# A change to a kernel

A Trainium2 kernel in raw Bass. Each change is traced through the code before it is run; then its result is given, and at the end why.

## The inputs

The reference program's inputs, by name, type and shape:

~~~text
L0_attn_x: float32 [4, 256, 256]
L0_attn_Wq: float32 [256, 256]
L0_attn_Wkv_down: float32 [64, 256]
L0_attn_Wk_up: float32 [256, 64]
L0_attn_Wv_up: float32 [256, 64]
L0_attn_Wo: float32 [256, 256]
L0_ffn_w_fc: float32 [1024, 256]
L0_ffn_w_proj: float32 [256, 1024]
~~~

## The kernel

This version passes the check below. Parts that the changes do not touch are left out, as marked.

~~~python
import concourse.bass as bass
from concourse import mybir
from contextlib import ExitStack
B, T, C, L, H, F = 4, 256, 256, 64, 16, 1024
HD = C // H
P = 128
WINDOW, SINK = 64, 4
TT_ = T // P
CC = C // P
FC = F // P
G = 4
NT = H // G
# ... lines 13 to 21 left out
def layer_kernel(nc, x, wq, wkv, wku, wvu, wo, wfc, wproj, c_idf, c_idb, c_mask0, c_mask1,
# ... lines 23 to 29 left out
    with ctx:
        def sb(name, shape, dt):
            return ctx.enter_context(nc.sbuf_tensor(name, shape, dt))
        def sem(name):
            return ctx.enter_context(nc.semaphore(name))
# ... lines 35 to 53 left out
        wpr_r = sb("wpr_r", [P, CC, F], fp32)
# ... lines 55 to 59 left out
        signs = sb("signs", [P, 2, FC * C], fp16)
        tern2 = sb("tern2", [P, CC * F], fp16)
# ... lines 62 to 65 left out
        tsum = sb("tsum", [P, CC], fp32)
# ... lines 67 to 73 left out
        pthr = sb("pthr", [P, 2], fp32)
# ... lines 75 to 98 left out
        lat = sb("lat", [P, T], fp16)
# ... lines 100 to 102 left out
        KH = sb("KH", [P, NT, T], fp16)
        KL = sb("KL", [P, NT, T], fp16)
# ... lines 105 to 125 left out
        gl = sb("gl", [P, 2, TT_, F], fp32)
# ... lines 127 to 131 left out
        gh = sb("gh", [P, TT_, F], fp16)
        glo = sb("glo", [P, TT_, F], fp16)
        ghT = sb("ghT", [P, TT_, FC, P], fp16)
# ... lines 135 to 137 left out
        acc = ctx.enter_context(nc.psum_tensor("acc", [P, 512], fp32))
# ... lines 139 to 148 left out
        w_tr = sem("w_tr"); w_ev = sem("w_ev"); w_lo = sem("w_lo"); w_sq = sem("w_sq"); w_sqtot = sem("w_sqtot")
# ... lines 150 to 155 left out
        lath_ok = stage("lath_ok", 2); latl_ok = stage("latl_ok", 2); qh_ok = stage("qh_ok", 1); q_ok = stage("q_ok", 1)
# ... lines 157 to 167 left out
        pr = stage("pr", TT_); ffn_ok = stage("ffn_ok", TT_)
        fcT_ok = sem("fcT_ok"); prT_ok = sem("prT_ok"); sparks = sem("sparks"); last_xa = sem("last_xa"); mm_last = sem("mm_last"); last_ok = sem("last_ok"); last_out = sem("last_out")
        att_ok = stage("att_ok", 1); xa_ok = stage("xa_ok", 1); o_ok = stage("o_ok", 1)
        def wait(eng, st, b, k=None):
            s, per = st
            v = b * per + (per if k is None else k)
            if v > 0:
                eng.wait_ge(s, v)
        def lat_bank(f):
            return slot("lat", f)[:, 0, 0:T] if f > 1 else aux[:, 0:T]
        x_v = x.rearrange("b (i p) c -> b p i c", p=P)
        out_v = out.rearrange("b (i p) c -> b p i c", p=P)
        def projection_slots(f):
            return [("f_q", f, 0, [(q_ok, f, 1)]), ("f_k", f, 0, [(kl_ok, f, 1)]),
                    ("f_v", f, 0, [(v_ok, f, 1), (vs_ok, f, 1), (red1s, f, 1)])]
        def maxima_slot(f, r):
            return [("f_p1", f, r, [(red1, f, r + 1)])]
        def score_slots(b, rounds):
            return [("p2", b, r, [(ex, b, r + 1)]) for r in rounds]
        def fc_slot(a, i):
            return [("fc", a, i, [(gelu, a, i + 1)])]
        ORDER = [("f_tr", 0, 0, [])] + projection_slots(0)
        for r in range(4):
# ... lines 191 to 203 stand in the diff
                ORDER += fc_slot(f, 0) + fc_slot(f, 1) if f == B - 1 else []
            else:
                ORDER += [("F2", b, 0, [])]
        AT = {(name, b, i): n for n, (name, b, i, _) in enumerate(ORDER)}
        def slot(name, b, i=0):
            return ring[(AT[(name, b, i)] + 2) % 3]
        block = ctx.enter_context(nc.Block())
        @block.sync
        def _(sp):
# ... lines 213 to 218 left out
            for dst, src in ((gmask, c_gmask), (vsmask, c_vsmask), (idb, c_idb), (mask0, c_mask0),
                             (mask1, c_mask1), (msink, c_msink)):
                view = dst[:].bitcast(mybir.dt.uint16) if dst.dtype == bf16 else dst[:]
                sp.dma_start(view, src).then_inc(ld_front, 16)
            sp.dma_start(wpr_r[:], wproj.rearrange("(c p) k -> p c k", p=P)).then_inc(ld_wp, 16)
            for dst, src in ((mov, c_mov), (bias, c_bias), (vsones, c_vsones)):
                view = dst[:].bitcast(mybir.dt.uint16) if dst.dtype == bf16 else dst[:]
                sp.dma_start(view, src).then_inc(ld_const, 16)
            def rows_turned(n):
                wait(sp, mm_q, n - 3)
                wait(sp, fc, n - 3)
                for ok, src, dst in ((xh_ok, xh, xhT), (xl_ok, xl, xlT)):
                    wait(sp, ok, n - 1)
                    sp.dma_start_transpose(dst[:, n % 3].rearrange("p i c n -> p (i c) n"), flat(src)).then_inc(xT_ok[0], 16)
            def hidden_high_turned(b, i):
                wait(sp, pr, b - 1, i + 1)
                wait(sp, gh_ok, b, i + 1)
                sp.dma_start_transpose(ghT[:, i], gh[:, i, :]).then_inc(gT_ok[i][0], 16)
# ... lines 237 to 240 left out
                sp.wait_ge(w_tern, 1)
                sp.dma_start_transpose(fcT[:].rearrange("p k c n -> p (k c) n"), tern[:, 0]).then_inc(fcT_ok, 16)
            def second_turned():
                sp.wait_ge(w_tern, 1 + CC)
                sp.dma_start_transpose(prT[:].rearrange("p c k n -> p (c k) n"), tern[:, 1]).then_inc(prT_ok, 16)
            for b in range(B):
# ... lines 247 to 258 stand in the diff
                    for i in range(TT_):
                        hidden_high_turned(b, i)
                        hidden_low_turned(b, i)
                wait(sp, xa_ok, b - 1)
                sp.dma_start(xres[:], x_v[b]).then_inc(ld_res[0], 16)
                if b:
# ... lines 265 to 272 left out
        def _(pool):
# ... lines 274 to 281 left out
            def norms(k, part):
# ... lines 283 to 285 left out
                nc.gpsimd.tensor_tensor(root[:, part], sq[:, part], rsq[:, part], ALU.mult).then_inc(roots, 1)
# ... lines 287 to 291 left out
            def second_row_factor(n):
                wait(pool, rstd1, n)
                nc.gpsimd.tensor_tensor(vr[:], mv1[:, :, 1], rs1[:], ALU.mult).then_inc(row2[0], 1)
                wait(pool, row2, n, 1)
                nc.gpsimd.tensor_tensor(vn[:], vr[:], rs1[:], ALU.mult).then_inc(row2[0], 1)
# ... lines 297 to 301 left out
            def first_scale(f):
# ... lines 303 to 305 left out
                nc.gpsimd.tensor_scalar(a1[:, f % 2, :], rs2[:, f % 2, :], gam[:, 0:1], None, ALU.mult).then_inc(a1_ok[0], 1)
            def second_scale(b):
# ... lines 308 to 312 left out
                wait(pool, ffn_ok, b - 1)
                if b == 0:
                    pool.wait_ge(means, 4)
                nc.gpsimd.tensor_scalar(a2[:], rsh[:], gam2[:, 0:1], None, ALU.mult).then_inc(a2_ok[0], 1)
            def residual(b):
                wait(pool, ffn_ok, b)
# ... lines 319 to 346 left out
        def _(act):
# ... lines 348 to 350 left out
            for n, w in enumerate((wq_r, wkv_r, wku_r, wvu_r, wo_r)):
# ... lines 352 to 356 left out
                nc.scalar.activation(junk[0:rows, n, 0:a * k].rearrange("p (a k) -> p a k", a=a), once, ACT.Square, accum_out=wsq[0:rows, n, 0:1]).then_inc(w_sq, 1)
# ... lines 358 to 377 left out
            def weight_signs(n):
                act.wait_ge((ld_wf, ld_wp)[n], 16)
                nc.scalar.activation(signs[:, n], flat((wfc_r, wpr_r)[n]), ACT.Sign).then_inc(w_sign[n], 1)
            def weight_magnitudes(n):
                act.wait_ge(w_sign[n], 1)
                k = FC * C // N_SUM
                w = flat((wfc_r, wpr_r)[n])
                for c in range(N_SUM):
                    nc.scalar.activation(w[:, c * k:(c + 1) * k], w[:, c * k:(c + 1) * k], ACT.Abs,
                                         accum_out=wsum[:, n, c:c + 1]).then_inc(w_abs[n], 1)
            def hidden(b, i):
# ... lines 389 to 393 left out
                nc.scalar.activation(gl[:, b % 2, i, :], flat(slot("fc", b, i)), ACT.Gelu, scale=a1[:, b % 2, i:i + 1]).then_inc(gelu[0], 1)
            def first_rows_high():
                act.wait_ge(tr_x, 1)
                nc.scalar.activation(xhT[:, 0], slot("f_tr", 0)[:, 0, :].rearrange("p (i c n) -> p i c n", i=TT_, c=CC), ACT.Copy).then_inc(xh_0, 1)
            def rows_high(n):
                wait(act, xn_ok, n)
                wait(act, xT_ok, n - 2)
                nc.scalar.activation(xh[:], xn[:], ACT.Copy).then_inc(xh_ok[0], 1)
            def hidden_high(b, i):
                wait(act, gelu, b, i + 1)
                if b == 0:
                    act.wait_ge(means, 2)
                wait(act, gT_ok[i], b - 1)
                nc.scalar.activation(gh[:, i, :], gl[:, b % 2, i, :], ACT.Copy, scale=gam_r[:, 0:1]).then_inc(gh_ok[0], 1)
# ... lines 408 to 411 left out
            def exponentials(b, r):
                tp, gp = divmod(r, 2)
                wait(act, s2, b, r + 1)
                if r == 0:
                    wait(act, pv, b - 1)
                nc.scalar.activation(E[:, 2 * gp:2 * gp + 2, 2 * tp:2 * tp + 2, :].rearrange("p g t q -> p g (t q)"), slot("p2", b, r)[:],
                                     ACT.Exp, scale=un[:, 0:1]).then_inc(ex[0], 1)
            def latents_high(f):
                wait(act, mm_lat, f)
                wait(act, mm_v, f - 1)
                nc.scalar.activation(lat[:], lat_bank(f), ACT.Copy).then_inc(lath_ok[0], 1)
                nc.scalar.activation(latS[:], lat_bank(f)[:, 0:SINK].unsqueeze(1).to_broadcast([P, H, SINK]),
                                     ACT.Copy).then_inc(lath_ok[0], 1)
            def queries_high(f):
                wait(act, mm_q, f)
                wait(act, q_ok, f - 2)
                nc.scalar.activation(flat(QH[:, f % 2]), slot("f_q", f)[:, 0, :], ACT.Copy).then_inc(qh_ok[0], 1)
            def keys_high(f):
                wait(act, mm_k, f)
                wait(act, s2, f - 1)
                nc.scalar.activation(flat(KH), flat(slot("f_k", f)), ACT.Copy, scale=KV_SCALE).then_inc(kh_ok[0], 1)
            def values_moved(f):
                wait(act, mm_v, f)
                wait(act, pv, f - 2)
                nc.scalar.activation(V[:, f % 2].rearrange("p j m s d -> p (j m) s d")[:, :, 0:3:2, :], flat(slot("f_v", f))[:, 0:3 * C]
                                     .rearrange("p (m s d) -> p m s d", s=2, d=HD), ACT.Copy, scale=KV_SCALE).then_inc(v_ok[0], 1)
            def attended_high(b, c):
                wait(act, y_ok, b, c + 1)
                if c == 0:
# ... lines 441 to 451 stand in the diff
                wait(act, o_ok, b - 1)
                nc.scalar.activation(att[:], acc[:].rearrange("p (i c) -> p i c", i=TT_), ACT.Copy, scale=un[:, 1:2]).then_inc(att_ok[0], 1)
            def table_ahead(b, function):
                done = 2 * b + (function == ACT.Exp)
                if done:
                    act.wait_ge(sparks, done)
# ... lines 458 to 465 left out
            queries_high(0)
            keys_high(0)
            values_moved(0)
            weight_signs(0)
            weight_magnitudes(0)
            weight_signs(1)
            weight_magnitudes(1)
            for b in range(B):
                f, a = b + 1, b - 1
                if b + 2 < B:
# ... lines 476 to 499 stand in the diff
                    if b == 0:
# ... lines 501 to 507 stand in the diff
                    hidden(b, 0)
                    attended_high(b, 1)
                    hidden_high(b, 0)
                    hidden(b, 1)
                    hidden_high(b, 1)
                    if f == B - 1:
# ... lines 514 to 520 left out
        def _(dve):
            pro = [0]
            def did_pro(ins):
                pro[0] += 1
                ins.then_inc(dve_pro, 1)
            def settle_pro():
                dve.wait_ge(dve_pro, pro[0])
            def squared_norms(k, part):
                dve.wait_ge(w_sqtot, k + 1)
                nc.vector.tensor_scalar(sq[:, part], acc[:, 0:10].rearrange("p (a c) -> p a c", a=5)[:, part, 0], LEAST, None, ALU.max).then_inc(bounds, 1)
            def scale_factors(k, part):
                dve.wait_ge(rsqs, k + 1)
                nc.vector.tensor_scalar(sc[:, part], rsq[:, part], NORM, None, ALU.mult).then_inc(scales, 1)
            def undo_factors():
                dve.wait_ge(roots, 2)
                did_pro(nc.vector.tensor_scalar(rr[:, 0:1], root[:, 0:1], root[:, 2:3], 1.0 / (NORM ** 2 * HD ** 0.5), ALU.mult, ALU.mult))
                did_pro(nc.vector.tensor_scalar(rr[:, 1:2], root[:, 4:5], root[:, 3:4], NORM ** -2, ALU.mult, ALU.mult))
                settle_pro()
                nc.vector.tensor_scalar(un[:], rr[:], root[:, 1:2], 1.0 / (NORM * KV_SCALE), ALU.mult, ALU.mult).then_inc(undo, 1)
            def low(ev, k, lo, src, hi):
                dve.wait_ge(w_ev, ev)
                nc.vector.scalar_tensor_tensor(out=lo, in0=src, scalar=sc[0:src.shape[0], k:k + 1], in1=hi,
                                               op0=ALU.mult, op1=ALU.subtract).then_inc(w_lo, 1)
# ... lines 544 to 558 left out
            def weight_means(n):
                at = slice(n, n + 1)
                dve.wait_ge(w_tot, n + 1)
                did_pro(nc.vector.tensor_reduce(out=gsum[:, at], in_=acc[:, n * N_SUM:(n + 1) * N_SUM], axis=AX.X, op=ALU.add))
                settle_pro()
                nc.vector.tensor_scalar(gam[:, at], gsum[:, at], 1.0 / (F * C), None, ALU.mult).then_inc(means, 1)
                did_pro(nc.vector.tensor_scalar(thr[:, at], gsum[:, at], 1.0 / (F * C), FFN_EPS, ALU.mult, ALU.add))
                if n == 0:
                    did_pro(nc.vector.tensor_scalar(gam_c[:], gsum[:, 0:1], 1.0 / (F * C), LEAST ** 3, ALU.mult, ALU.max))
                settle_pro()
                nc.vector.tensor_scalar(pthr[:, at], thr[:, at], 0.5, None, ALU.mult).then_inc(w_thr, 1)
                dve.wait_ge(means, 2 * n + 1)
                if n == 0:
                    nc.vector.reciprocal(gam_r[:], gam_c[:]).then_inc(means, 1)
                else:
                    nc.vector.tensor_scalar(gam2[:], gam[:, 0:1], gam[:, 1:2], None, ALU.mult).then_inc(means, 1)
            def first_ternary():
                dve.wait_ge(w_abs[0], N_SUM)
# ... lines 577 to 589 stand in the diff
                for c in range(CC):
                    nc.vector.tensor_scalar(tern[:, 1, c * F:(c + 1) * F], tern2[:, c * F:(c + 1) * F], tmean[:, c:c + 1], None,
                                            ALU.subtract).then_inc(w_tern, 1)
            def row_stats(n):
                wait(dve, ld_x, n)
                for i in range(TT_):
                    nc.vector.bn_stats(st1[:, i, :], xin[:, i, :]).then_inc(st1_ok[0], 1)
                wait(dve, st1_ok, n)
                wait(dve, row2, n - 1)
                for i in range(TT_):
                    nc.vector.bn_aggr(mv1[:, i, :], st1[:, i, :]).then_inc(var1[0], 1)
            def row_norm(n):
                wait(dve, rstd1, n)
                wait(dve, var1, n)
                if n:
                    dve.wait_ge(tr_x, 1)
                wait(dve, xh_ok, n - 2)
                wait(dve, xl_ok, n - 2)
                for i in range(TT_):
                    nc.vector.tensor_scalar(xn[:, i, :], xin[:, i, :], mv1[:, i, 0:1], rs1[:, i:i + 1],
                                            ALU.subtract, ALU.mult).then_inc(xn_ok[0], 1)
            def first_rows_low():
                dve.wait_ge(xh_0, 1)
                nc.vector.tensor_tensor(xlT[:, 0], slot("f_tr", 0)[:, 0, :].rearrange("p (i c n) -> p i c n", i=TT_, c=CC), xhT[:, 0], ALU.subtract).then_inc(xl_0, 1)
            def rows_low(n):
                wait(dve, xn_ok, n)
                wait(dve, xh_ok, n - 1)
                wait(dve, xT_ok, n - 2)
                nc.vector.tensor_tensor(xl[:], xn[:], xh[:], ALU.subtract).then_inc(xl_ok[0], 1)
            def latents_low(f):
                wait(dve, lath_ok, f)
                nc.vector.tensor_tensor(lat[L:P], lat_bank(f)[L:P], lat[L:P], ALU.subtract).then_inc(latl_ok[0], 1)
                nc.vector.tensor_tensor(latS[L:P], lat_bank(f)[L:P, 0:SINK].unsqueeze(1).to_broadcast([L, H, SINK]), latS[L:P], ALU.subtract).then_inc(latl_ok[0], 1)
            def queries(f):
                wait(dve, qh_ok, f)
                nc.vector.tensor_tensor(flat(QL[:, f % 2]), slot("f_q", f)[:, 0, :], flat(QH[:, f % 2]), ALU.subtract).then_inc(q_ok[0], 1)
            def keys_low(f):
                wait(dve, kh_ok, f)
                nc.vector.scalar_tensor_tensor(out=flat(KL), in0=flat(slot("f_k", f)), scalar=KV_SCALE,
                                               in1=flat(KH), op0=ALU.mult, op1=ALU.subtract).then_inc(kl_ok[0], 1)
            def sink_keys(f, low_half):
                st, done = (kl_ok, bdl_ok) if low_half else (kh_ok, bdh_ok)
                wait(dve, st, f)
                src = KL if low_half else KH
                for u in range(2):
                    o = (BDL if low_half else BDH)[:, u, 2 * u * SINK:]
                    o = bass.AP(o.tensor, o.offset, [o.ap[0], [SINK, 2], [NT * SINK, G], [1, SINK]])
                    nc.vector.tensor_tensor(o, src[:, 2 * u:2 * u + 2, 0:SINK].unsqueeze(2).to_broadcast([P, 2, G, SINK]),
                                            gmask[:].unsqueeze(1).unsqueeze(3).to_broadcast([P, 2, G, SINK]), ALU.mult).then_inc(done[0], 1)
            def sink_values(f):
                wait(dve, v_ok, f)
                wait(dve, pv, f - 1, 1)
                nc.vector.scalar_tensor_tensor(out=vs[:], in0=slot("f_v", f)[:, 1, C:C + P].rearrange("p (h d) -> p h d", d=HD), scalar=KV_SCALE,
                                               in1=vsmask[:].unsqueeze(2).to_broadcast([P, H // 2, HD]), op0=ALU.mult, op1=ALU.mult).then_inc(vs_ok[0], 1)
            def sink_row_maxima(f):
                wait(dve, v_ok, f)
                nc.vector.tensor_reduce(out=flat(smx), in_=slot("f_v", f)[:, 1, 512 - TT_ * H * SINK:512].rearrange("p (h s) -> p h s", s=SINK),
                                        axis=AX.X, op=ALU.max).then_inc(red1s[0], 1)
            def maxima(f, r):
                wait(dve, s1, f, r + 1)
                i, gp = divmod(r, 2)
                nc.vector.tensor_reduce(out=mx[:, i, 8 * gp:8 * gp + 8], in_=slot("f_p1", f, r)[:].rearrange("p a (t k) -> p (a t) k", t=NT),
                                        axis=AX.X, op=ALU.max).then_inc(red1[0], 1)
            def row_maxima(f):
# ... lines 654 to 658 left out
                nc.vector.tensor_scalar(mhl[:, :, 0, :], mm[:], -1.0, None, ALU.mult).then_inc(m_ok[0], 1)
                wait(dve, m_ok, f, 1)
                nc.vector.scalar_tensor_tensor(out=mhl[:, :, 1, :], in0=mm[:], scalar=-1.0, in1=mhl[:, :, 0, :],
                                               op0=ALU.mult, op1=ALU.subtract).then_inc(m_ok[0], 1)
# ... lines 663 to 666 left out
            def hidden_stats(b, i):
                wait(dve, gelu, b, i + 1)
                for j in range(2):
                    nc.vector.bn_stats(sth[:, i, j, :], gl[:, b % 2, i, 512 * j:512 * j + 512]).then_inc(sth_ok[0], 1)
                wait(dve, sth_ok, b, 2 * i + 2)
                if i == 0:
                    wait(dve, a2_ok, b - 1)
                nc.vector.bn_aggr(mvh[:, i, :], flat(sth[:, i])).then_inc(varh[0], 1)
            def hidden_low(b, i):
                wait(dve, gh_ok, b, i + 1)
                wait(dve, gT_ok[i], b - 1)
                nc.vector.scalar_tensor_tensor(out=glo[:, i, :], in0=gl[:, b % 2, i, :], scalar=gam_r[:, 0:1],
                                               in1=gh[:, i, :], op0=ALU.mult, op1=ALU.subtract).then_inc(glo_ok[0], 1)
            def normalised(b, c):
                wait(dve, pv, b, c + 1)
                o = (acc, aux)[c]
# ... lines 683 to 687 left out
                nc.vector.tensor_tensor(y[:, c, :], o[:, 0:T], rden[:, c, :], ALU.mult).then_inc(y_ok[0], 1)
# ... lines 689 to 693 left out
            def last_sum(b, i):
                wait(dve, pr, b, i + 1)
# ... lines 696 to 698 left out
                nc.vector.scalar_tensor_tensor(out=xff[:, i, :], in0=slot("F2", b)[:, i, 0:C], scalar=a2[:, i:i + 1],
                                               in1=xres[:, i, :], op0=ALU.mult, op1=ALU.add).then_inc(last_xa, 1)
            def last_result(b, i):
# ... lines 702 to 704 left out
                nc.vector.scalar_tensor_tensor(out=ob[:, i, :], in0=(aux, acc)[i][:, 0:C], scalar=un[:, 1:2],
                                               in1=xff[:, i, :], op0=ALU.mult, op1=ALU.add).then_inc(last_ok, 1)
            row_stats(0)
            squared_norms(0, UPPER)
            row_norm(0)
            scale_factors(0, UPPER)
            squared_norms(1, LOWER)
            down_weights_low()
            first_rows_low()
            scale_factors(1, LOWER)
            query_weights_low()
            key_weights_low()
# ... lines 717 to 725 stand in the diff
            sink_values(0)
            sink_row_maxima(0)
# ... lines 728 to 754 stand in the diff
                    first_ternary()
# ... lines 756 to 769 stand in the diff
                    maxima(f, 0)
                    maxima(f, 1)
                    normalised(b, 1)
                    attended_low(b, 0)
                    attended_low(b, 1)
                    maxima(f, 2)
# ... lines 776 to 781 stand in the diff
                    hidden_low(b, 1)
                    normalised(b, 0)
                    normalised(b, 1)
                    attended_low(b, 0)
                    attended_low(b, 1)
                    for i in range(TT_):
                        last_sum(b, i)
                    for i in range(TT_):
# ... lines 790 to 796 stand in the diff
                n = taken[0]
                taken[0] += 1
                assert ORDER[n][:3] == (name, b, i), (ORDER[n][:3], name, b, i)
                if n >= 3:
                    for st, at, k in ORDER[n - 3][3]:
                        wait(pe, st, at, k)
                    if n == 3:
                        pe.wait_ge(xl_0, 1)
                    if n == 4:
                        pe.wait_ge(w_lo, N_LO)
                return ring[(n + 2) % 3]
            def kept_busy(n, bank):
                pe.wait_ge(ones_ok, 1)
                for _ in range(n):
                    nc.tensor.matmul(bank[:, 0:P], ones[:], ones[:], start=True, stop=True)
# ... lines 812 to 833 left out
            def weight_norms(k, part):
# ... lines 835 to 837 left out
                nc.tensor.matmul(acc[:, 2 * part.start:2 * part.stop], ones[:], flat(wsq[:, part]), start=True, stop=True).then_inc(w_sqtot, 1)
            def weight_totals(n):
                pe.wait_ge(w_abs[n], N_SUM)
                pe.wait_ge(bounds, 2)
                if n:
                    pe.wait_ge(w_thr, n)
                nc.tensor.matmul(acc[:, n * N_SUM:(n + 1) * N_SUM], ones[:], wsum[:, n, :], start=True, stop=True).then_inc(w_tot, 1)
            def transposed_rows():
                s = take("f_tr", 0)
# ... lines 847 to 851 left out
            def latents(f):
                if f == 0:
                    pe.wait_ge(xh_0, 1)
                    pe.wait_ge(xl_0, 1)
                    pe.wait_ge(w_lo, 2)
                wait(pe, xT_ok, f - 1)
                if f == 1:
                    wait(pe, exs, 0)
                o = take("lat", f)[:, 0, 0:T] if f > 1 else aux[:, 0:T]
                for n, (x_half, w_half) in enumerate(HALVES):
                    for c in range(CC):
                        last = nc.tensor.matmul(o.rearrange("p (i n) -> p i n", i=TT_), wkvT[:, w_half, c].rearrange("p d l -> p (d l)"), (xhT, xlT)[x_half][:, f % 3, :, c, :],
                                                start=(n == 0 and c == 0), stop=(n == 2 and c == CC - 1))
                last.then_inc(mm_lat[0], 1)
            def q_products(f):
                if f == 0:
                    pe.wait_ge(w_ev, 2)
                s = take("f_q", f)
                for u in range(2):
                    for n, (x_half, w_half) in enumerate(((0, 0), (1, 0), (0, 1))):
                        if f == 0 and u == 0 and w_half:
                            pe.wait_ge(w_lo, 3)
                        for c in range(CC):
                            last = nc.tensor.matmul(s[:, 0, u * T:(u + 1) * T].rearrange("p (i n) -> p i n", i=TT_),
                                                    wqT[:, w_half, c, u * P:(u + 1) * P], (xhT, xlT)[x_half][:, f % 3, :, c, :],
                                                    start=(n == 0 and c == 0), stop=(n == 2 and c == CC - 1), skip_group_check=True)
                last.then_inc(mm_q[0], 1)
            def k_products(f):
# ... lines 880 to 889 stand in the diff
                                                start=(w_half == 0), stop=(w_half == 1), skip_group_check=True)
                last.then_inc(mm_k[0], 1)
            def v_products(f):
                s = take("f_v", f)
                for j in range(3):
                    for w_half in range(2):
                        last = nc.tensor.matmul(s[:, j // 2, (j % 2) * C:(j % 2 + 1) * C], lat[:, BLK * j:BLK * j + P],
# ... lines 897 to 913 left out
            def window_maxima(f, r):
# ... lines 915 to 917 left out
                s = take("f_p1", f, r)
# ... lines 919 to 929 left out
            def window_maxima_paired(f, i):
                pair = (take("f_p1", f, 2 * i), take("f_p1", f, 2 * i + 1))
# ... lines 932 to 941 left out
            def fc_tile(b, i):
                pe.wait_ge(fcT_ok, 16)
                s = take("fc", b, i)
                for n in range(2):
                    for m, (c, src) in enumerate([(c, src) for src in (xhT, xlT) for c in range(CC)]):
                        last = nc.tensor.matmul(s[:, n, :].rearrange("p (k n) -> p k n", n=P), src[:, b % 3, i, c, :], fcT[:, 4 * n:4 * n + 4, c, :],
                                                start=(m == 0), stop=(m == 2 * CC - 1))
                last.then_inc(fc[0], 1)
            def maxima_transposed(b):
                wait(pe, m_ok, b)
                wait(pe, y_ok, b - 1)
                if b == 0:
                    wait(pe, latl_ok, 0)
# ... lines 955 to 958 left out
            def sink_scores(b):
# ... lines 960 to 967 left out
                for u in range(2):
                    for K, q in ((BDH, QH), (BDH, QL), (BDL, QH)):
                        for d in range(2):
                            last = nc.tensor.matmul(aux[d * n:(d + 1) * n, 0:T], K[:, u, :], q[:, b % 2, u, :], start=False,
                                                    stop=(u == 1 and K is BDL), skip_group_check=True)
                last.then_inc(s2s[0], 1)
            def window_scores(b, r):
                tp, gp = divmod(r, 2)
                s = take("p2", b, r)
                for j in range(2):
                    for a in range(2):
                        hm = NT * (2 * gp + a) + 2 * tp + j
                        nc.tensor.matmul(s[:, a, T * j:T * j + BLK], bias[:, hm, :], mov[:, 0:BLK],
                                         start=(j == 0), stop=False, skip_group_check=True)
                        nc.tensor.matmul(s[:, a, T * j + BLK:T * j + T], bias[:, H + hm, :], mov[:, BLK:T],
                                         start=False, stop=False, skip_group_check=True)
                for j in range(2):
                    t = 2 * tp + j
                    for q0, n, k0 in ((0, P, 0), (P, BLK, BLK), (P + BLK, BLK, P)):
                        for K, q in ((KH, QH), (KH, QL), (KL, QH)):
                            for a in range(2):
                                g = 32 * (2 * gp + a)
                                last = nc.tensor.matmul(s[:, a, T * j + q0:T * j + q0 + n], K[g:g + 32, t, k0:k0 + P],
                                                        q[g:g + 32, b % 2, t // 2, q0:q0 + n], start=False, stop=True, skip_group_check=True)
                last.then_inc(s2[0], 1)
            def window_scores_paired(b, tp):
                pair = (take("p2", b, 2 * tp), take("p2", b, 2 * tp + 1))
                for gp, s in enumerate(pair):
                    for j in range(2):
                        for a in range(2):
                            hm = NT * (2 * gp + a) + 2 * tp + j
                            nc.tensor.matmul(s[:, a, T * j:T * j + BLK], bias[:, hm, :], mov[:, 0:BLK],
                                             start=(j == 0), stop=False, skip_group_check=True)
                            nc.tensor.matmul(s[:, a, T * j + BLK:T * j + T], bias[:, H + hm, :], mov[:, BLK:T],
                                             start=False, stop=False, skip_group_check=True)
                for j in range(2):
                    t = 2 * tp + j
                    for q0, n, k0 in ((0, P, 0), (P, BLK, BLK), (P + BLK, BLK, P)):
                        for K, q in ((KH, QH), (KH, QL), (KL, QH)):
                            for g in range(G):
                                last = nc.tensor.matmul(pair[g // 2][:, g % 2, T * j + q0:T * j + q0 + n], K[32 * g:32 * g + 32, t, k0:k0 + P],
                                                        q[32 * g:32 * g + 32, b % 2, t // 2, q0:q0 + n], start=False, stop=True, skip_group_check=True)
                last.then_inc(s2[0], 2)
# ... lines 1011 to 1022 stand in the diff
                n = H * SINK
                wait(pe, ex, b, 2 * c + 2)
                if c == 0:
                    wait(pe, vs_ok, b)
# ... lines 1027 to 1033 stand in the diff
                        for d, o in enumerate((acc, aux)):
                            nc.tensor.matmul(o[:, part * T:(part + 1) * T], w[d * n:(d + 1) * n].rearrange("p h d -> p (h d)"), ES[d * n:(d + 1) * n],
                                             start=(part == 0), stop=False, skip_group_check=True)
                for s in range(2):
                    for q0, m, j in ((0, P, 0), (P, BLK, 1), (P + BLK, BLK, 2)):
                        for part in range(2):
                            for k in range(4):
                                t, g = 2 * c + s, k
                                w = pair_ones[:, s:s + 2, :] if part else V[:, b % 2, j, 4 * c + k, s:s + 2, :]
                                last = nc.tensor.matmul((acc, aux)[c][32 * k:32 * k + 32, part * T + q0:part * T + q0 + m], w.rearrange("p a d -> p (a d)"),
                                                        E[:, g, t, q0:q0 + m], start=False, stop=True, skip_group_check=True)
                last.then_inc(pv[0], 1)
            def output_product(b):
                wait(pe, yh_ok, b)
                wait(pe, yl_ok, b)
                for j in range(TT_):
                    for n, (y_half, w_half) in enumerate(HALVES):
                        for c in range(CC):
                            last = nc.tensor.matmul(acc[:, j * C:(j + 1) * C], (yhT, ylT)[y_half][:, c, j * P:(j + 1) * P], woT[:, w_half, c, :],
                                                    start=(n == 0 and c == 0), stop=(n == 2 and c == CC - 1), skip_group_check=True)
                last.then_inc(mm_wo[0], 1)
            def last_output_product(b):
                for c in range(CC):
# ... lines 1057 to 1060 left out
                    for j, o in enumerate((aux, acc)):
# ... lines 1062 to 1072 left out
            latents(0)
            q_products(0)
            k_products(0)
            v_products(0)
            for r in range(4):
                window_maxima(0, r)
                kept_busy(2, aux)
            weight_totals(0)
            kept_busy(4, aux)
            for b in range(B):
                f, a = b + 1, b - 1
# ... lines 1084 to 1113 stand in the diff
                    fc_tile(b, 0)
                    window_maxima_paired(f, 1)
                    fc_tile(b, 1)
                    if f == B - 1:
                        fc_tile(f, 0)
                        fc_tile(f, 1)
                    output_product(b)
                else:
                    values(b, 0)
                    values(b, 1)
                    last_bank = take("F2", b)
                    for i in range(TT_):
                        second_product(b, i, last_bank[:, i, 0:C])
# ... lines 1127 to 1180 left out
~~~

## The check

Each version is built for the chip and then run in the instruction-level simulator with its race detector on. The run must end, and the outputs must be finite and agree with the reference within bounds. A version can fail by a data race, a semaphore race, a deadlock, NaN or inf, wrong values, a read of memory that it has not written, or a refusal by the build. The simulator fills memory that was never written with NaN and refuses most reads of bytes that still belong to an earlier tile.

## Change 1, to the kernel above

~~~diff
--- before.py
+++ after.py
@@ -191,13 +191,15 @@
             ORDER += maxima_slot(0, r)
         for b in range(B):
             f, a = b + 1, b - 1
-            ORDER += [("lat", f, 0, [(latl_ok, f, 2)])] if 0 < b and f < B else []
+            second = [("F2", a, 0, [(ffn_ok, a, TT_)])]
             if 0 < b and f < B:
-                q_slot, *other_slots = projection_slots(f)
-                ORDER += score_slots(b, (0, 1)) + [q_slot] + score_slots(b, (2, 3)) + other_slots
+                q_slot, k_slot, v_slot = projection_slots(f)
+                ORDER += [("lat", f, 0, [(latl_ok, f, 2)]), q_slot] + score_slots(b, (0, 1)) + [k_slot] + score_slots(b, (2, 3))
+                ORDER += (second if b == 1 else []) + [v_slot]
+            elif b == 0:
+                ORDER += score_slots(b, range(4)) + projection_slots(f)
             else:
-                ORDER += score_slots(b, range(3)) + ([("F2", a, 0, [(ffn_ok, a, TT_)])] if f == B else []) + score_slots(b, (3,))
-                ORDER += projection_slots(f) if f < B else []
+                ORDER += score_slots(b, (0, 1)) + second + score_slots(b, (2, 3))
             if f < B:
                 ORDER += maxima_slot(f, 0) + maxima_slot(f, 1)
                 ORDER += fc_slot(b, 0) + maxima_slot(f, 2) + maxima_slot(f, 3) + fc_slot(b, 1)
@@ -247,12 +249,13 @@
                 if b:
                     hidden_high_turned(b - 1, 0)
                     hidden_high_turned(b - 1, 1)
+                    if b == 1:
+                        second_turned()
                     hidden_low_turned(b - 1, 0)
                     hidden_low_turned(b - 1, 1)
                 else:
                     rows_turned(1)
                     first_turned()
-                    second_turned()
                 if b + 2 < B:
                     rows_turned(b + 2)
                 if b == B - 1:
@@ -441,11 +444,11 @@
                     wait(act, mm_wo, b - 1)
                 nc.scalar.activation(yhT[:, c, :], y[:, c, :], ACT.Copy).then_inc(yh_ok[0], 1)
             def ffn_scaled(b, i):
-                wait(act, pr, b)
+                wait(act, pr, b, i + 1)
                 wait(act, a2_ok, b)
                 if i == 0:
                     wait(act, xa_ok, b - 1)
-                src = slot("F2", b)[:, i, 0:C] if b == B - 2 else acc[:, i * C:(i + 1) * C]
+                src = acc[:, i * C:(i + 1) * C] if b == 1 else slot("F2", b)[:, i, 0:C]
                 nc.scalar.activation(ffn[:, i, :], src, ACT.Copy, scale=a2[:, i:i + 1]).then_inc(ffn_ok[0], 1)
             def attended(b):
                 wait(act, mm_wo, b)
@@ -476,24 +479,30 @@
                     next_rows(b + 2)
                 if 0 < b and f < B:
                     latents_high(f)
+                    queries_high(f)
                 if b == 0:
                     rows_high(1)
+                else:
+                    attended(a)
                 sink_exponentials(b)
                 exponentials(b, 0)
                 exponentials(b, 1)
-                if b:
-                    attended(a)
                 if 0 < b and f < B:
-                    queries_high(f)
-                if 0 < b and b + 2 < B:
-                    rows_high(b + 2)
-                exponentials(b, 2)
+                    keys_high(f)
                 if f == B:
                     hidden_high(b, 0)
+                    hidden_high(b, 1)
+                if b == 2:
+                    ffn_scaled(a, 0)
+                if f == B:
+                    ffn_scaled(a, 0)
+                    ffn_scaled(a, 1)
+                exponentials(b, 2)
                 exponentials(b, 3)
-                if f == B:
-                    hidden_high(b, 1)
-                if b:
+                if b == 2:
+                    ffn_scaled(a, 1)
+                if b == 1:
+                    rows_high(b + 2)
                     ffn_scaled(a, 0)
                     ffn_scaled(a, 1)
                 if f < B:
@@ -501,7 +510,7 @@
                         latents_high(1)
                         queries_high(1)
                         rows_high(2)
-                    keys_high(f)
+                        keys_high(1)
                     values_moved(f)
                     table_ahead(b, ACT.Gelu)
                     attended_high(b, 0)
@@ -577,13 +586,13 @@
                 dve.wait_ge(w_thr, 1)
                 nc.vector.scalar_tensor_tensor(out=tern[:, 0], in0=flat(wfc_r), scalar=pthr[:, 0:1], in1=signs[:, 0],
                                                op0=ALU.is_gt, op1=ALU.mult).then_inc(w_tern, 1)
-            def second_ternary():
+            def second_ternary(c):
                 dve.wait_ge(w_abs[1], N_SUM)
                 dve.wait_ge(w_thr, 2)
-                for c in range(CC):
-                    did_pro(nc.vector.scalar_tensor_tensor(out=tern2[:, c * F:(c + 1) * F], in0=wpr_r[:, c, :], scalar=pthr[:, 1:2],
-                                                           in1=signs[:, 1, c * F:(c + 1) * F], op0=ALU.is_gt, op1=ALU.mult,
-                                                           accum_out=tsum[:, c:c + 1]))
+                did_pro(nc.vector.scalar_tensor_tensor(out=tern2[:, c * F:(c + 1) * F], in0=wpr_r[:, c, :], scalar=pthr[:, 1:2],
+                                                       in1=signs[:, 1, c * F:(c + 1) * F], op0=ALU.is_gt, op1=ALU.mult,
+                                                       accum_out=tsum[:, c:c + 1]))
+            def second_centred():
                 settle_pro()
                 did_pro(nc.vector.tensor_scalar(tmean[:], tsum[:], 1.0 / F, None, ALU.mult))
                 settle_pro()
@@ -717,9 +726,8 @@
             latents_low(0)
             value_weights_low()
             output_weights_low()
-            row_stats(1)
+            queries(0)
             dve.wait_ge(ld_front, N_FRONT)
-            queries(0)
             sink_keys(0, False)
             keys_low(0)
             maxima(0, 0)
@@ -728,27 +736,18 @@
             maxima(0, 1)
             maxima(0, 2)
             maxima(0, 3)
+            row_stats(1)
             row_maxima(0)
             sink_keys(0, True)
-            undo_factors()
             dve.wait_ge(ld_const, N_CONST)
             for b in range(B):
                 f, a = b + 1, b - 1
+                if f == B:
+                    hidden_low(a, 0)
+                    hidden_low(a, 1)
                 maxima_moved(b)
-                if b:
-                    hidden_low(a, 0)
-                    if f < B:
-                        latents_low(f)
-                    hidden_low(a, 1)
-                    if b + 2 < B:
-                        row_stats(b + 2)
-                    hidden_stats(a, 0)
-                    if b + 2 < B:
-                        row_norm(b + 2)
-                    hidden_stats(a, 1)
-                    if b + 2 < B:
-                        rows_low(b + 2)
-                else:
+                if b == 0:
+                    undo_factors()
                     row_norm(1)
                     weight_means(0)
                     rows_low(1)
@@ -756,14 +755,35 @@
                     weight_means(1)
                     row_stats(2)
                     latents_low(1)
+                    queries(1)
                     row_norm(2)
-                    second_ternary()
-                    rows_low(2)
+                elif b == 1:
+                    second_ternary(0)
+                    latents_low(2)
+                    queries(2)
+                    second_ternary(1)
+                    second_centred()
+                    hidden_low(0, 0)
+                    hidden_low(0, 1)
+                    row_stats(3)
+                elif b == 2:
+                    hidden_low(1, 0)
+                    latents_low(3)
+                    queries(3)
+                    hidden_low(1, 1)
+                    hidden_stats(1, 0)
+                    hidden_stats(1, 1)
                 if f < B:
-                    queries(f)
                     sink_keys(f, False)
                     keys_low(f)
                     sink_keys(f, True)
+                    if b == 0:
+                        rows_low(2)
+                    if b == 1:
+                        row_norm(3)
+                        hidden_stats(0, 0)
+                        hidden_stats(0, 1)
+                        rows_low(3)
                     normalised(b, 0)
                     sink_values(f)
                     sink_row_maxima(f)
@@ -776,6 +796,8 @@
                     maxima(f, 3)
                     row_maxima(f)
                 else:
+                    hidden_stats(a, 0)
+                    hidden_stats(a, 1)
                     hidden_stats(b, 0)
                     hidden_stats(b, 1)
                     hidden_low(b, 0)
@@ -790,7 +812,7 @@
                         last_result(b, i)
         @block.tensor
         def _(pe):
-            N_KV, N_LO = 6, 7
+            N_K, N_V, N_LO = 5, 6, 7
             HALVES = ((0, 0), (0, 1), (1, 0))
             taken = [0]
             def take(name, b, i=0):
@@ -880,10 +902,12 @@
                 wait(pe, lath_ok, f)
                 wait(pe, latl_ok, f)
                 if f == 0:
-                    pe.wait_ge(w_lo, N_KV)
+                    pe.wait_ge(w_lo, N_K)
                     pe.wait_ge(memsets, N_SET)
                 s = take("f_k", f)
                 for t in range(NT):
+                    if f == 0 and t == 2:
+                        pe.wait_ge(w_lo, N_V)
                     for w_half in range(2):
                         last = nc.tensor.matmul(s[:, t // 2, (t % 2) * T:(t % 2 + 1) * T],
                                                 wkT[:, w_half, t % 2, t // 2 * G:t // 2 * G + G].rearrange("p g e d -> p (g e d)"), lat[:],
@@ -1011,12 +1035,12 @@
             def second_product(b, i, o):
                 wait(pe, gT_ok[i], b)
                 pe.wait_ge(prT_ok, 16)
-                if b + 2 < B and i == 0:
+                if b == 1 and i == 0:
                     wait(pe, att_ok, b)
                 for k in range(FC):
                     for src in (ghT, gloT):
                         last = nc.tensor.matmul(o.rearrange("p (c n) -> p c n", n=P), src[:, i, k, :], prT[:, :, k, :],
-                                                start=((i == 0 or b + 2 >= B) and k == 0 and src is ghT),
+                                                start=((i == 0 or b != 1) and k == 0 and src is ghT),
                                                 stop=(k == FC - 1 and src is gloT), skip_group_check=True)
                 last.then_inc(pr[0], 1)
             def values(b, c):
@@ -1027,7 +1051,8 @@
                     wait(pe, v_ok, b)
                     wait(pe, exs, b)
                     wait(pe, att_ok, b - 1)
-                    wait(pe, ffn_ok, min(b - 1, B - 3))
+                    if b == 2:
+                        wait(pe, ffn_ok, 1)
                     if b + 1 < B:
                         wait(pe, latl_ok, b + 1)
                     for part, w in enumerate((vs, vsones)):
@@ -1084,30 +1109,35 @@
                 maxima_transposed(b)
                 if 0 < b and f < B:
                     latents(f)
+                    q_products(f)
                 sink_scores(b)
-                if 0 < b and f < B:
+                if b == 0:
+                    window_scores(b, 0)
+                    weight_totals(1)
+                    for r in range(1, 4):
+                        window_scores(b, r)
+                    latents(1)
+                    q_products(1)
+                    k_products(1)
+                else:
                     window_scores_paired(b, 0)
-                    q_products(f)
-                    window_scores_paired(b, 1)
-                    second_product(a, 0, acc[:, 0:C])
-                    second_product(a, 1, acc[:, C:2 * C])
-                else:
-                    window_scores(b, 0)
-                    if b == 0:
-                        weight_totals(1)
-                    window_scores(b, 1)
-                    window_scores(b, 2)
-                    if b:
+                    if f < B:
+                        k_products(f)
+                    if b == 2:
+                        second_product(1, 0, acc[:, 0:C])
+                    if f == B:
                         bank = take("F2", a)
                         for i in range(TT_):
                             second_product(a, i, bank[:, i, 0:C])
-                    window_scores(b, 3)
-                    if b == 0:
-                        latents(1)
-                        q_products(1)
+                    window_scores_paired(b, 1)
+                    if b == 2:
+                        second_product(1, 1, acc[:, C:2 * C])
                 if f < B:
-                    k_products(f)
                     values(b, 0)
+                    if b == 1:
+                        bank = take("F2", 0)
+                        for i in range(TT_):
+                            second_product(0, i, bank[:, i, 0:C])
                     v_products(f)
                     window_maxima_paired(f, 0)
                     values(b, 1)
~~~

### Trace

1. The diff, hunk by hunk.
 - ORDER: new sequence for the 3 ring slots. F2 entries now exist for images 0 and 2, plus the one for 3.
 - SP: `second_turned()` moves to b=1 (tern, prT).
 - `ffn_scaled`: waits `pr` at i+1. The source is `acc` for b == 1, else a ring slot.
 - ACT loop: attended, queries_high, keys_high, rows_high, hidden_high and ffn_scaled are reordered.
 - `keys_high(1)` is now under b == 0.
 - `second_ternary(c)` and `second_centred()` are split (tern2, tsum, tmean, dve_pro).
 - DVE prologue: queries(0), row_stats(1) and undo_factors move.
 - DVE loop: reordered per image.
 - PE constants: N_K=5, N_V=6.
 - `k_products`: waits 5, then 6 at t == 2.
 - `second_product`: att_ok wait and start flag now depend on b == 1.
 - `values`: the ffn_ok wait is only for b == 2.
 - PE loop: reordered to follow ORDER.

2. Does every `take` agree with ORDER? Indices: 0 f_tr, 1-3 projections, 4-7 maxima, 8-11 p2(0), 12-14 q1,k1,v1, 15-20 maxima and fc.
 - b=1: 21 lat, 22 q2, 23-24 p2, 25 k2, 26-27 p2, 28 F2(0), 29 v2, 30-35. PE takes latents(2), q_products(2), pair 0, k_products(2), pair 1, values(1,0), F2(0), v_products(2). This matches.
 - b=2: 36 lat, 37 q3, 38-39 p2, 40 k3, 41-42 p2, 43 v3, 44-49, then 50-51 fc(3). PE uses `acc` for image 1, so no F2 take. This matches.
 - b=3: 52-53 p2, 54 F2(2), 55-56 p2, 57 F2(3). This matches, and the assert holds. `slot("F2", 1)` is never evaluated, because the conditional picks `acc` for b == 1.

3. Does `keys_high(2)`, now before `exponentials(1, 2)`, deadlock? It waits `s2` of image 1, all four, so pair (1,1) must finish. That pair takes 26 and 27, released by entries 23 and 24: ex(1,1) and ex(1,2), both issued earlier on ACT. k_products(2) takes 25, released by 22, q_ok(2). DVE `queries(2)` follows second_ternary(0) and latents_low(2), neither of which needs a later ACT step. Entry 28 waits kl_ok(2), which follows keys_high(2). No cycle.

4. The same at b=2. Before pair (2,1), PE issues second_product(1,0).
 - It waits att_ok(1), and `attended(1)` is earlier on ACT.
 - It waits gT_ok[0](1), which needs hidden_low(1,0); DVE issues that directly after maxima_moved(2).
 - It waits prT_ok, set in SP's b=1.
 ACT's keys_high(3) is therefore reachable. `ffn_scaled(1, 0)` needs a2_ok(1), fed by hidden_stats(1,·) in DVE's b=2, with nothing printed in front that waits on later ACT work. The Pool loop is left out. No cycle in the printed lines.

5. Late second ternary: SP at b=1 waits `w_tern` 1+CC = 3 before the low transposes. DVE issues second_ternary(0), (1) and second_centred before hidden_low(0,0), and none of them waits on SP's second transposes. `settle_pro()` waits for every did_pro so far, both tsum columns included, before tmean is read. Closed.

6. rows 3 and image 3.
 - row_norm(3) follows sink_keys(2, True). rows_high(3) follows exponentials(1,3). rows_low(3) then finds xh_ok at 3. SP rows_turned(3) needs both, and latents(3) comes a whole image later.
 - At b=3, hidden_high(3,i) waits gT_ok[i](2). This needs hidden_low(2,i), now before maxima_moved(3), whose gh_ok(2) came at the end of ACT's b=2. Entry 54 waits gelu(3,2), also from ACT's b=2. No cycle.

7. Weight waits: k_products waits w_lo 5, and the old threshold 6 returns at t == 2. Whether t = 0, 1 need only five depends on the left-out `key_weights_low`. DVE issues it before latents_low(0), and k_products also waits latl_ok(0), a later DVE op on an in-order queue. The exact increment numbers are not printed, so there is no finding here. v_products still follows the wait at 6.

8. `values` without its old wait: the accumulators are `acc` and `aux`. At b=1 the image-0 product now goes to a ring slot, so `acc` needs only att_ok(0). At b=3 F2(2) is in a slot too. At b=2 `wait(pe, ffn_ok, 1)` covers both image-1 reads of `acc`. Closed.

9. The relaxed wait: `wait(act, pr, b, i + 1)`. For F2 slots, i selects a separate 512-column half, `[:, i, 0:C]`, hence another bank, so reading half 0 while half 1 is written is harmless. For b == 1 the source is `acc[:, i * C:(i + 1) * C]`. `acc` is `[P, 512]` fp32, 2048 bytes per partition, exactly one bank holding both halves. Is ffn_scaled(1,0)'s read ordered against second_product(1,1)'s write?
 - ACT at b=2: exponentials (2,0), (2,1), keys_high(3), `ffn_scaled(a, 0)`, exponentials(2,2), (2,3), `ffn_scaled(a, 1)`. The first ffn_scaled waits pr at 1·2+1 = 3, satisfied once second_product(1,0) is done.
 - PE at b=2: second_product(1,0), pair (2,1), second_product(1,1) into `acc[:, C:2 * C]`.
 - Waits of PE in between: takes 41 and 42 wait entries 38 and 39, meaning ex(2,1) and ex(2,2). Both come from exponentials issued before ffn_scaled(1,0), so they say nothing about it.
 - second_product(1,1) itself waits gT_ok[1](1) and prT_ok. The att_ok wait is for i == 0 only. gT_ok[1] comes from SP transposes fed by gh_ok and glo_ok, earlier than ffn_scaled(1,0).
 - `wait(pe, ffn_ok, 1)` stands in values(2,0), after the write.
 Nothing orders the ACT read of columns 0:256 against the PE write of columns 256:512, in one bank and all quadrants.

10. Is that a fault although the columns are disjoint? The Trainium skill's PSUM page says a TensorE write and a ScalarE read in one bank and quadrant at once raise PSUM_COLLISION even at disjoint columns, and tells authors to guard by bank. The old `wait(act, pr, b)` required both products (pr = 4) before either read, and excluded this. The kernel guards the like case in `weight_totals`: `pe.wait_ge(w_thr, n)` holds a write to other columns of `acc` until DVE has read. The suspicion stands.

11. Accumulation bits: start is true for i == 0, k == 0, high source, and false for i = 1, so columns 256:512 find cleared bits and overwrite. Nothing else printed writes `acc` between the two products. The values are right if the timing is kind.

12. Weighing: ring order, deadlock paths, ternary split and `values` waits close on the printed lines. The fault found is the unguarded sharing of `acc`'s bank in image 1, between ffn_scaled(1,0) and second_product(1,1). The missing order exists on every run, though the actual overlap depends on timing. The forecast is a race report on the PSUM bank, at b = 2.

Verdict before the run: it fails with a data race (chance of passing: 21 in 100).

### Result

The version failed with a data race.

~~~text
PsumBankConflict: PSUM bank conflict (core 0): Activation READ(acc) and the earlier PE WRITE(acc) both use PSUM bank 7, partitions 0-31, and nothing orders them: the earlier instruction is PE instruction #1257 and engine Activation is only synchronized with PE instructions through #1241.
Prior Instruction I-2346 :  PE Matmult out=[dt.float32@acc_set+256:[[512, 128], [1, 256]]] in=[dt.float16@prT_set+896:[[2048, 128], [1024, 2], [1, 128]], dt.float16@gloT_set+1920:[[2048, 128], [1, 128]]] start_tensor_calc=False stop_tensor_calc=True tile_size=(128, 128) tile_position=(0, 0)  update:S[pr]++1
Current Instruction I-455 : ACT Activation wait:S[xa_ok]>=1 out=[dt.float32@ffn_set:[[512, 128], [1, 256]]] in=[dt.float32@acc_set:[[512, 128], [1, 256]], 0, dt.float32@a2_set:[[2, 128], [1, 1]], 0] func=ActivationFunctionType.Copy  update:S[ffn_ok]++1
~~~

## Trying a fix

Step 9 found this fault. ACT I-455 is `ffn_scaled(1, 0)` reading `acc` columns 0:256; PE #1257 (I-2346), writing `acc_set+256`, ends `second_product(1, 1)`; ACT is synchronized only through #1241. For image 1 the read must wait for both products, as `wait(act, pr, b)` did.

~~~diff
--- before.py
+++ after.py
@@ -445,5 +445,5 @@
                 nc.scalar.activation(yhT[:, c, :], y[:, c, :], ACT.Copy).then_inc(yh_ok[0], 1)
             def ffn_scaled(b, i):
-                wait(act, pr, b, i + 1)
+                wait(act, pr, b, TT_ if b == 1 else i + 1)
                 wait(act, a2_ok, b)
                 if i == 0:
~~~

The image 1 read now needs pr = 4, so both writes to `acc` precede it. ACT stops before `exponentials(2, 2)`, but PE reaches `second_product(1, 1)` with only ex(2,1), ex(2,2) and earlier transposes, so no cycle shows. Images 0 and 2 keep the relaxed wait on separate banks. Left-out Pool order, or another race behind this first report, is the remaining risk in so large a reordering. Chance of passing: 72 in 100.

The patched version passed the check.

The run confirms that image 1's read is ordered after both products; it was not on a chip. This cures the fault, giving up the relaxed wait for image 1: `exponentials(2, 2)` now sits behind `second_product(1, 1)`. The forecast's "only ex(2,1), ex(2,2)" is too narrow: PE also waits `latl_ok` and `q_ok` of image 3 and `att_ok` of image 1. That the ring halves are separate banks rests on left-out lines. A PE wait for the first `ffn_ok` of image 1 is another place, untested.

## Why change 1 failed

The Trainium skill's PSUM page gives the rule: guard by bank and quadrant, not by address. It measures a TensorE write with a ScalarE read as a collision even at disjoint columns, with status 1004 and mostly wrong data read, so a run on a chip would be at fault whenever the accesses overlap. Before the change, one count covering both products protected these lines.

The trace in hindsight. The forecast was right, by the real cause. Steps 9 and 10 decided it. Step 9 left out a useful detail without erring: `keys_high(3)` waits for all of image 2's `s2`, so ACT reaches the read after pair (2, 1), when `second_product(1, 1)` comes next on PE. Step 9's claim that the ring halves are separate banks and step 7's reading of `key_weights_low` rest on left-out lines; step 4 leaves out the Pool loop. The patched version keeps the new ORDER, the split ternary work and the `values` waits, which supports those closures in the simulator.

To carry over. When a change relaxes a consumer's wait from all parts of a result to one part, check whether the other parts lie in the same PSUM bank and quadrants, since disjoint columns there do not separate a TensorE write from a ScalarE or VectorE read.
